# A change to a kernel

A Trainium2 kernel in raw Bass. Each change is traced through the code before it is run; then its result is given, and at the end why.

## The kernel

This version passes the check below. Parts that the changes do not touch are left out, as marked.

~~~python
import math
from contextlib import ExitStack
import concourse.bass as bass
from concourse import mybir
F32 = mybir.dt.float32
F16 = mybir.dt.float16
BF16 = mybir.dt.bfloat16
I32 = mybir.dt.int32
ALU = mybir.AluOpType
ACT = mybir.ActivationFunctionType
AX_X = mybir.AxisListType.X
SUM = bass.bass_isa.ReduceOp.add
P = 128
# ... lines 14 to 23 left out
EXP, TOPK, HID = 8, 4, 1024
HC = HID // P
SLOTS = 256
SB = SLOTS // P
BLOCKS = (TOPK * B * N + EXP * (P - 1)) // P
FULL = (BLOCKS - EXP) // SB
ETILES = FULL + BLOCKS - SB * FULL
# ... lines 31 to 34 left out
INIT_SLOTS = P
CAP = B * N
REC = 16
RING = 8
ROWS = B * N + TRASH
FLAT = XH * KEYS
FCH = -(-FLAT // P)
ROW = 2 * C
LN_EPS = 1e-5
MASKED = -1e30
XSCALE = 64.0
WTARGET = 2.0 ** 14
ROOT_BIAS = 2.0 ** 64
PER = N * B // P
HTARGET = 2.0 ** 10
LOGIT0 = 1024 - 512 - XPC * KEYS
CONST_STEPS = 25 + 3 * FCH + TOPK + EXP
IDENT_MADE, ONES_MADE = 2, 3
PIECES = 4
ROUTE_STEPS = 16
HALVES = 2
HT = TB // HALVES
KG = 4
EXPONENT = 0x7F800000
SPAN = [(c * P // KEYS, -(-min((c + 1) * P, FLAT) // KEYS)) for c in range(FCH)]
SPAN_MAX = max(b - a for a, b in SPAN)
# ... lines 61 to 67 stand in the diff
    b, i = divmod(s, TB + 1)
    return TB * b + i if 0 <= b < B and i < TB else None
def chain_tile(s, d):
    return first_tile(s - (TB + 1) - d)
# ... lines 72 to 80 stand in the diff
        return [(b, t // HT, t % HT)]
    if b == B - 1 and t < HT // 2:
        return [(b, 0, 2 * t), (b, 0, 2 * t + 1)]
    return []
def bank_uses():
    tr, sm, big = {}, {}, {}
    def use(table, *key):
        table[key] = len(table)
    for w in range(4):
        for o in range(CC):
            use(tr, "w", w, o)
    use(tr, "x", 0)
    for half in range(CC):
        use(sm, "cv", half)
    for s in range(STEPS):
        a, after = first_tile(s), first_tile(s + 1)
        c0, c1, c2, c3, c4 = (chain_tile(s, d) for d in range(5))
        b, i = divmod(s - TB - 2, TB + 1)
        if i == 0 and 0 <= b < B:
            for c in range(CC):
                use(sm, "kt", b, c)
        if c1 is not None:
            use(tr, "z", c1)
        if c0 is not None:
            use(tr, "q", c0)
        if a is not None:
# ... lines 107 to 113 left out
        if split_piece(s) is not None:
            use(sm, "nm", split_piece(s))
# ... lines 116 to 130 left out
            use(sm, "rt", c4)
        if closing(s) is not None:
            for c in range(CC):
                use(sm, "st", closing(s), c)
        for half in range(HALVES):
            b, i = divmod(s - HALF_STEPS[half], TB + 1)
            if i == 1 and 0 <= b < B:
                use(sm, "pos", b, half)
    use(sm, "cnt")
    return tr, sm, big
TR, SM, BIG = bank_uses()
BIG_ORDER = list(BIG)
def layer_kernel(nc, x, ctx, mask, Wq, bq, Wk, bk, Wv, bv, Wo, bo, ln_g, ln_b, xb, router, up, down, out):
    rows = nc.dram_tensor("token_rows", [ROWS, ROW // 2], F32, kind="Internal").ap()
    acc = nc.dram_tensor("token_sums", [ROWS, C], F32, kind="Internal").ap()
    slots = nc.dram_tensor("slot_records", [EXP * CAP, REC], I32, kind="Internal").ap()
    with ExitStack() as all_:
        def keep(name, shape, dt):
            return all_.enter_context(nc.sbuf_tensor(name, shape, dt))
        k = {
            "wu": keep("w_up", [P, EXP, 2, CC, HID], F16),
            "wd": keep("w_down", [P, EXP, 2, HC, C], F16),
            "wpow": keep("w_pow", [P, 2 * EXP], F32),
            "counted": keep("counted", [P, EXP, HT + 1], F32),
            "ident": keep("ident", [P, P], F32),
            "ones": keep("ones", [P, P], F32),
# ... lines 157 to 163 stand in the diff
def attention(nc, k, rows, acc, slots, x, ctx, mask, Wq, bq, Wk, bk, Wv, bv, Wo, bo, ln_g, ln_b, xb, router, up, down):
    st = ExitStack()
    with st:
        def sb(name, shape, dt=F32):
            return st.enter_context(nc.sbuf_tensor(name, shape, dt))
        def ps(name, shape, dt=F32):
            return st.enter_context(nc.psum_tensor(name, shape, dt))
        def sem(name):
            return st.enter_context(nc.semaphore(name))
        ident, ones, nhalf, counted = k["ident"], k["ones"], k["nhalf"], k["counted"]
        QK = sb("QK", [P, TB, 2 * C])
        V = sb("V", [P, TB, CC, P + 1])
        XA = sb("XA", [P, 2, C])
        XRES = sb("XRES", [P, 2, C])
        Z = sb("Z", [P, C])
        X1 = sb("X1", [P, 3, C])
        X2 = sb("X2", [P, 3, C])
        XR = sb("XR", [P, 2, ROW], F16)
        wqkv = sb("wqkv", [P, CC, 3 * C])
        woT = sb("woT", [P, CC, C])
        bias = sb("bias", [P, 3 * C])
        cvec = sb("cvec", [P, C])
        xT = sb("xinT", [P, CC, P])
        qT = sb("qT", [P, CC, P])
        zT = sb("zT", [P, CC, P])
        x1T = sb("x1T", [P, CC, P])
# ... lines 190 to 228 left out
        before = sb("before", [P, P])
# ... lines 230 to 240 left out
        wcl = sb("wcl", [P, 1])
        wrp = sb("wrp", [P, 1])
        wsc = sb("wsc", [P, 1])
        trans = [ps(f"trans{i}", [P, 4, P]) for i in range(2)]
        small = [ps(f"small{i}", [P, 512]) for i in range(2)]
        big = [ps(f"big{i}", [P, 1024]) for i in range(2)]
        w_nat = QK[:, :, :].rearrange("p t c -> p (t c)")[:, 0:4 * CC * C].rearrange("p (w o c) -> p w o c", w=4, o=CC)
        slots_init = k["wu"][:, 0].rearrange("p s c h -> p (s c h)").bitcast(I32).rearrange("p (s w) -> p s w", w=REC)
        zeros = k["wu"][:, 1].rearrange("p s c h -> p (s c h)").bitcast(F32)[:, 0:C]
        spare = QK[:, :, :].rearrange("p t c -> p (t c)")
        carved = [0]
        def carve(*shape):
            n = math.prod(shape)
            at = spare[:, carved[0]:carved[0] + n]
            carved[0] += n
            return at.rearrange("p (a b) -> p a b", b=shape[1]) if len(shape) == 2 else at
        steps, cmpt, tiles, endt, start, first = carve(PER), carve(EXP, PER), carve(EXP), carve(EXP), carve(EXP), carve(EXP)
        blocks, endb, startb = carve(EXP), carve(EXP), carve(EXP)
        expert_slot, iof, io, expi = carve(EXP), carve(ETILES), carve(ETILES).bitcast(I32), carve(EXP).bitcast(I32)
        past, hot, parts = carve(ETILES, EXP + 1), carve(ETILES, EXP), carve(ETILES, EXP)
        inv, fac, slot_sum, te = carve(2 * EXP), carve(3, EXP), carve(ETILES), carve(ETILES)
        made, table_step = sem("made"), sem("table_step")
        setup_loaded, setup_loaded2 = sem("setup_loaded"), sem("setup_loaded2")
        consts, zeros_ready, zeros_stored = sem("consts"), sem("zeros_ready"), sem("zeros_stored")
        slots_made, slots_cleared = sem("slots_made"), sem("slots_cleared")
        xa_loaded = [sem(f"xa_loaded{i}") for i in range(2)]
        xres_loaded = [sem(f"xres_loaded{i}") for i in range(2)]
# ... lines 268 to 274 stand in the diff
        lnbb_ready, woT_ready = sem("lnbb_ready"), sem("woT_ready")
        mask_step, mask_ready = sem("mask_step"), sem("mask_ready")
        kv_ready, qm_ready, qs_ready, qe_ready, kmx_ready = (
            sem("kv_ready"), sem("qm_ready"), sem("qs_ready"), sem("qe_ready"), sem("kmx_ready"))
        kdown_ready, state_ready = sem("kdown_ready"), sem("state_ready")
        kdiag_ready, ks_ready, ke_ready, rst_ready = sem("kdiag_ready"), sem("ks_ready"), sem("ke_ready"), sem("rst_ready")
        rden_ready, xc_ready = sem("rden_ready"), sem("xc_ready")
        stat_ready = [sem(f"stat_ready{i}") for i in range(3)]
        mv_ready = [sem(f"mv_ready{i}") for i in range(3)]
        ve_ready = [sem(f"ve_ready{i}") for i in range(3)]
        rstd_ready = [sem(f"rstd_ready{i}") for i in range(3)]
        z_ready, x1_ready, x2_ready = sem("z_ready"), sem("x1_ready"), sem("x2_ready")
        xm_ready, xmb_ready, p_ready, xr8_ready, r2_ready = (
            sem("xm_ready"), sem("xmb_ready"), sem("p_ready"), sem("xr8_ready"), sem("r2_ready"))
        hi_ready, lo_ready = sem("hi_ready"), sem("lo_ready")
        route_step, le_shift, le_ready, counted_ready = sem("route_step"), sem("le_shift"), sem("le_ready"), sem("counted_ready")
        records_step, records_ready = sem("records_step"), sem("records_ready")
        wsq_ready, wstep, wsc_ready, whi_ready, w_split = (
            sem("wsq_ready"), sem("wstep"), sem("wsc_ready"), sem("whi_ready"), sem("w_split"))
        x_in = x.rearrange("b (t p) c -> (b t) p c", p=P)
        rows_out = rows[0:B * N, :].rearrange("(t p) r -> t p r", p=P)
        acc_out = acc[0:B * N, :].rearrange("(t p) c -> t p c", p=P)
        up_in = up.rearrange("e (c p) h -> e p c h", p=P)
        down_in = down.rearrange("e (c p) d -> e p c d", p=P)
        def tr_bank(key):
            return trans[TR[key] % 2]
        def sm_bank(key):
            return small[SM[key] % 2]
        def big_bank(key):
# ... lines 304 to 310 stand in the diff
        def _(sp):
            for w, mat in enumerate((Wq, Wk, Wv, Wo)):
                sp.dma_start(w_nat[:, w, :, :], mat.rearrange("(o p) c -> p o c", p=P)).then_inc(setup_loaded, 16)
                if w < 2:
                    sp.dma_start(XA[:, w, :], x_in[w]).then_inc(xa_loaded[w], 16)
            for w, vec in enumerate((bq, bk, bv)):
                sp.dma_start(bias[:, w * C:(w + 1) * C], vec.partition_broadcast(P)).then_inc(setup_loaded2, 16)
            sp.dma_start(cvec[:, :], bo.partition_broadcast(P)).then_inc(setup_loaded2, 16)
            sp.dma_start(bcol[:, :], xb.partition_broadcast(P)).then_inc(setup_loaded2, 16)
            sp.dma_start(gb[:, 0, :], ln_g.rearrange("(c p) -> p c", p=P), allow_slow_non_contiguous=True).then_inc(setup_loaded2, 16)
            sp.dma_start(gb[:, 1, :], ln_b.rearrange("(c p) -> p c", p=P), allow_slow_non_contiguous=True).then_inc(setup_loaded2, 16)
            sp.dma_start(rw[:, :, :], router.rearrange("(c p) e -> p c e", p=P)).then_inc(setup_loaded2, 16)
            def load_input(g):
                sp.wait_ge(tr_ready, TR["x", g - 2] + 1)
                sp.dma_start(XA[:, g % 2, :], x_in[g]).then_inc(xa_loaded[g % 2], 16)
            def load_residual(g):
                if g >= 2:
                    sp.wait_ge(sm_free, SM["wo", g - 2] + 1)
                sp.dma_start(XRES[:, g % 2, :], x_in[g]).then_inc(xres_loaded[g % 2], 16)
            def load_context(b):
                if b >= 1:
                    sp.wait_ge(sm_ready, SM["kt", b - 1, CC - 1] + 1)
                    sp.wait_ge(mask_ready, b)
                sp.dma_start(ctx_sb[:, :], ctx[b, :, 0:C]).then_inc(ctx_loaded, 16)
                sp.dma_start(mint[:, :], mask[b:b + 1, :]).then_inc(mask_loaded, 16)
            def load_values(b):
                if b == 0:
                    sp.wait_ge(consts, CONST_STEPS)
                else:
                    sp.wait_ge(sm_ready, SM["pv", TB * b - 1] + 1)
                for c, p, h, key, n in SEGMENTS:
                    sp.dma_start(vx[p:p + n, c, h - SPAN[c][0], 0:XD], ctx[b, key:key + n, C + h * XD:C + (h + 1) * XD]).then_inc(vx_loaded, 16)
            def clear_memory():
                sp.wait_ge(zeros_ready, 1)
                for j in range(SB):
                    at = slice(B * N + j * P, B * N + (j + 1) * P)
                    sp.dma_start(rows[at, :], zeros).then_inc(zeros_stored, 16)
                    sp.dma_start(acc[at, :], zeros).then_inc(zeros_stored, 16)
                sp.wait_ge(slots_made, 2)
                for i in range(EXP * CAP // (P * INIT_SLOTS)):
                    sp.dma_start(slots[i * P * INIT_SLOTS:(i + 1) * P * INIT_SLOTS, :].rearrange("(p s) w -> p s w", p=P), slots_init
                                 ).then_inc(slots_cleared, 16)
            def load_piece(n):
# ... lines 354 to 363 stand in the diff
                sp.wait_ge(hi_ready, g + 1)
                sp.wait_ge(lo_ready, g + 1)
                sp.dma_start(rows_out[g], XR[:, g % 2, :].bitcast(F32)).then_inc(rows_stored[g % 2], 16)
            for s in range(STEPS):
                g = first_tile(s + 2)
                if g is not None and g >= 2:
                    load_input(g)
                g = chain_tile(s + 1, 1)
                if g is not None:
                    load_residual(g)
                b, i = divmod(s - TB, TB + 1)
                if i == 0 and 0 <= b < B:
# ... lines 376 to 385 stand in the diff
            for i in range(3):
                sp.wait_ge(acc_stored[i], 16 * len(range(i, NT, 3)))
            for i in range(2):
                sp.wait_ge(rows_stored[i], 16 * len(range(i, NT, 2)))
        @block.gpsimd
        def _(pool):
            n = [0]
            def done(ins):
                n[0] += 1
                ins.then_inc(consts, 1)
                pool.wait_ge(consts, n[0])
            done(pool.memset(ident[:, :], 0.0))
            done(pool.affine_select(out=ident[:, :], in_=ident[:, :], compare_op=ALU.not_equal, fill=1.0,
                                    base=0, pattern=[[-1, P]], channel_multiplier=1))
            done(pool.memset(ones[:, :], 1.0))
            done(pool.memset(V[:, :, :, P:P + 1], 1.0))
            pool.memset(zeros, 0.0).then_inc(zeros_ready, 1)
            done(pool.memset(slots_init[:, :, :], 0))
            pool.iota(slots_init[:, :, 0:1].rearrange("p s w -> p (s w)"), pattern=[[1, INIT_SLOTS]], base=0, channel_multiplier=INIT_SLOTS).then_inc(slots_made, 1)
            done(pool.memset(nhalf[:, :], -0.5))
            done(pool.memset(one16[:, :], 1.0))
            done(pool.memset(vx[:, :, :, :], 0.0))
            for c, (h0, h1) in enumerate(SPAN):
                col = vx[:, c, 0:h1 - h0, XD]
                done(pool.memset(col, 1.0))
                done(pool.affine_select(out=col, in_=col, compare_op=ALU.is_ge, fill=0.0, base=c * P - h0 * KEYS,
# ... lines 412 to 453 left out
            def mask_row(b):
                pool.wait_ge(mask_loaded, 16 * (b + 1))
# ... lines 456 to 467 left out
            for s in range(STEPS):
# ... lines 469 to 486 left out
                b, i = divmod(s - TB - 1, TB + 1)
                if i == 0 and 0 <= b < B:
                    mask_row(b)
                if s == STEPS - 2:
                    pool.wait_ge(tr_ready, TR["q", NT - 1] + 1)
                    pool.iota(io[:, :], pattern=[[1, ETILES]], base=0, channel_multiplier=0).then_inc(made, 1)
                    pool.iota(expi[:, :], pattern=[[CAP, EXP]], base=0, channel_multiplier=0).then_inc(made, 1)
                    pool.memset(past[:, :, 0:1], 1.0).then_inc(made, 1)
                    pool.wait_ge(made, 1)
                    pool.tensor_copy(iof[:, :], io[:, :]).then_inc(made, 1)
                    pool.wait_ge(made, 2)
                    pool.tensor_copy(expert_slot[:, :], expi[:, :]).then_inc(made, 1)
            for t in range(HT):
                scatter(B - 1, HALVES - 1, t * TOPK, TOPK)
            for half in range(HALVES):
                pool.wait_ge(scattered[half], 16 * HT * TOPK * B)
        @block.scalar
        def _(act):
            for w in range(4):
                for o in range(CC):
                    act.wait_ge(tr_ready, TR["w", w, o] + 1)
                    dst = wqkv[:, :, w * C + o * P:w * C + (o + 1) * P] if w < 3 else woT[:, :, o * P:(o + 1) * P]
                    act.activation(dst, tr_bank(("w", w, o))[:, 0:CC, :], ACT.Copy).then_inc(tr_copied, 1)
            def copy_turned(dst, kind, g, scale=1.0):
                act.wait_ge(tr_ready, TR[kind, g] + 1)
                act.activation(dst[:, :, :], tr_bank((kind, g))[:, 0:CC, :], ACT.Copy, scale=scale).then_inc(tr_copied, 1)
            def copy_probs(kind, g):
                rows_, at, n = (P, 0, 4) if kind == "pa" else (FLAT - 4 * P, 4, 1)
                act.wait_ge(tr_ready, TR[kind, g] + 1)
                if g >= 1:
                    act.wait_ge(sm_ready, SM["pv", g - 1] + 1)
                act.activation(pT[0:rows_, at:at + n, :], tr_bank((kind, g))[0:rows_, 0:n, :], ACT.Copy).then_inc(tr_copied, 1)
            def high_place(n):
# ... lines 520 to 526 stand in the diff
                act.activation(high_place(n), staging(n), ACT.Copy, scale=wsc[:, 0:1]).then_inc(whi_ready, 1)
            def shares(b, half):
                act.wait_ge(le_shift, HALVES * b + half + 1)
                at = slice(HT * half, HT * (half + 1))
                act.activation(le[:, at, :], le[:, at, :], ACT.Exp).then_inc(le_ready, 1)
            copy_turned(xT, "x", 0)
            for s in range(STEPS):
                a, after = first_tile(s), first_tile(s + 1)
                c0, c1, c2, c3, c4 = (chain_tile(s, d) for d in range(5))
                if c1 is not None:
                    copy_turned(zT, "z", c1)
                if c0 is not None:
                    copy_turned(qT, "q", c0)
                if a is not None:
                    act.wait_ge(big_ready, BIG["qkv", a] + 1)
                    if a >= TB:
                        act.wait_ge(sm_ready, SM["st", a // TB - 1, CC - 1] + 1)
                    src = big_bank(("qkv", a))
                    act.activation(QK[:, a % TB, C:2 * C], src[:, 0:C], ACT.Copy).then_inc(kv_ready, 1)
                    act.activation(V[:, a % TB, :, 0:P], src[:, C:2 * C].rearrange("p (c d) -> p c d", c=CC), ACT.Copy).then_inc(kv_ready, 1)
                if c2 is not None:
                    copy_turned(x1T, "x1", c2, XD ** -0.5)
                if after is not None:
                    copy_turned(xT, "x", after)
                for half in range(HALVES):
                    b, i = divmod(s - HALF_STEPS[half] - 1, TB + 1)
                    if i == 0 and 0 <= b < B:
                        shares(b, half)
# ... lines 555 to 563 stand in the diff
                b = closing(s)
                if b is not None:
                    for q in range(KG):
                        act.wait_ge(ks_ready, KG * b + q + 1)
                        at = slice(q * TB // KG, (q + 1) * TB // KG)
                        act.activation(QK[:, at, C:2 * C], QK[:, at, C:2 * C], ACT.Exp).then_inc(ke_ready, 1)
                if c4 is not None:
                    act.wait_ge(x2_ready, c4 + 1)
                    if c4 >= 2:
                        act.wait_ge(rows_stored[c4 % 2], 16 * (c4 // 2))
                    act.activation(XR[:, c4 % 2, 0:C], X2[:, c4 % 3, :], ACT.Copy, scale=XSCALE).then_inc(hi_ready, 1)
                    copy_turned(x2T, "x2", c4)
# ... lines 576 to 583 stand in the diff
                dve.wait_ge(sm_ready, SM[key] + 1)
                return sm_bank(key)
            dve.wait_ge(setup_loaded2, 16 * 8)
            dve.wait_ge(consts, ONES_MADE)
            for c in range(CC):
                dve.tensor_scalar(kdiag[:, c, :], ones[:, :], gb[:, 1, c:c + 1], None, ALU.mult).then_inc(lnbb_ready, 1)
            for c in range(CC):
                cv = small_wait(("cv", c))
                dve.tensor_tensor(cvec[:, c * P:(c + 1) * P], cv[:, 0:P], cvec[:, c * P:(c + 1) * P], ALU.add).then_inc(sm_free, 1)
            for c in range(CC):
                dve.tensor_scalar(woT[:, c, :], woT[:, c, :], gb[:, 0, c:c + 1], None, ALU.mult).then_inc(woT_ready, 1)
            def scale(n):
                at = k["wpow"][:, n:n + 1]
                norm2 = small_wait(("nm", n))
                dve.tensor_scalar(wcl[:, :], norm2[:, 0:1], 1e-30, None, ALU.max).then_inc(sm_free, 1)
                dve.wait_ge(sm_free, SM["nm", n] + 1)
                dve.tensor_scalar(wcl[:, :].bitcast(I32), wcl[:, :].bitcast(I32), 1, EXPONENT, ALU.logical_shift_right, ALU.bitwise_and).then_inc(wstep, 1)
                dve.wait_ge(wstep, 3 * n + 1)
                dve.tensor_scalar(at, wcl[:, :], ROOT_BIAS, None, ALU.mult).then_inc(wstep, 1)
                dve.wait_ge(wstep, 3 * n + 2)
                dve.reciprocal(wrp[:, :], at).then_inc(wstep, 1)
                dve.wait_ge(wstep, 3 * n + 3)
                dve.tensor_scalar(wsc[:, :], wrp[:, :], WTARGET, None, ALU.mult).then_inc(wsc_ready, 1)
            def split_low(n):
                wt = (k["wu"], k["wd"])[n % 2]
                at = wt[:, n // 2, :, :, :].rearrange("p s c h -> p s (c h)")
                dve.wait_ge(whi_ready, n + 1)
                dve.scalar_tensor_tensor(out=at[:, 1, :], in0=staging(n), scalar=wsc[:, 0:1], in1=at[:, 0, :],
                                         op0=ALU.mult, op1=ALU.subtract).then_inc(w_split, 1)
            def sums(kind, g, src):
                dve.bn_stats(stat[:, kind, g % 2, :], src).then_inc(stat_ready[kind], 1)
# ... lines 615 to 625 left out
            def take_qkv(g):
                i = g % TB
                src = big_bank(("qkv", g))
                dve.wait_ge(big_ready, BIG["qkv", g] + 1)
                dve.tensor_tensor(QK[:, i, 0:C], src[:, 2 * C:3 * C], bias[:, 0:C], ALU.add).then_inc(big_free, 1)
# ... lines 631 to 641 left out
            def key_maximum(b):
# ... lines 643 to 645 left out
                for c in range(CC):
                    dve.tensor_scalar(kdiag[:, c, :], ident[:, :], km2[:, c:c + 1], None, ALU.mult).then_inc(kdiag_ready, 1)
# ... lines 648 to 725 left out
            def tile_tables():
# ... lines 727 to 747 left out
                done(dve.tensor_reduce(tiles[:, :], cmpt[:, :, 1:PER:2], AX_X, ALU.add))
                done(dve.tensor_tensor_scan(endt[:, :], ones[:, 0:EXP], tiles[:, :], 0.0, ALU.mult, ALU.add))
                done(dve.tensor_tensor(start[:, :], endt[:, :], tiles[:, :], ALU.subtract))
                done(dve.tensor_scalar(endt[:, :], endt[:, :], float(FULL), None, ALU.min))
                done(dve.tensor_scalar(start[:, :], start[:, :], float(FULL), None, ALU.min))
                done(dve.tensor_tensor(tiles[:, :], endt[:, :], start[:, :], ALU.subtract))
                done(dve.scalar_tensor_tensor(out=blocks[:, :], in0=tiles[:, :], scalar=-float(SB), in1=blocks[:, :], op0=ALU.mult, op1=ALU.add))
                done(dve.tensor_tensor_scan(endb[:, :], ones[:, 0:EXP], blocks[:, :], 0.0, ALU.mult, ALU.add))
                done(dve.tensor_tensor(startb[:, :], endb[:, :], blocks[:, :], ALU.subtract))
                done(dve.tensor_tensor(past[:, 0:FULL, 1:EXP + 1], iof[:, 0:FULL].unsqueeze(2).to_broadcast([P, FULL, EXP]),
                                       endt[:, :].unsqueeze(1).to_broadcast([P, FULL, EXP]), ALU.is_ge))
                done(dve.tensor_tensor(past[:, FULL:ETILES, 1:EXP + 1], iof[:, 0:ETILES - FULL].unsqueeze(2).to_broadcast([P, ETILES - FULL, EXP]),
                                       endb[:, :].unsqueeze(1).to_broadcast([P, ETILES - FULL, EXP]), ALU.is_ge))
                done(dve.tensor_reduce(te[:, :], past[:, :, 1:EXP], AX_X, ALU.add))
                done(dve.tensor_tensor(hot[:, :, :], past[:, :, 0:EXP], past[:, :, 1:EXP + 1], ALU.subtract))
                done(dve.scalar_tensor_tensor(out=first[:, :], in0=start[:, :], scalar=-float(SLOTS), in1=expert_slot[:, :], op0=ALU.mult, op1=ALU.add))
                done(dve.scalar_tensor_tensor(out=expert_slot[:, :], in0=tiles[:, :], scalar=float(SLOTS), in1=expert_slot[:, :], op0=ALU.mult, op1=ALU.add))
                done(dve.scalar_tensor_tensor(out=expert_slot[:, :], in0=startb[:, :], scalar=-float(P), in1=expert_slot[:, :], op0=ALU.mult, op1=ALU.add))
                for at, base, size in ((slice(0, FULL), first, SLOTS), (slice(FULL, ETILES), expert_slot, P)):
                    n_at = at.stop - at.start
                    done(dve.tensor_tensor(parts[:, at, :], hot[:, at, :], base[:, :].unsqueeze(1).to_broadcast([P, n_at, EXP]), ALU.mult))
                    done(dve.tensor_reduce(slot_sum[:, at], parts[:, at, :], AX_X, ALU.add))
                    done(dve.scalar_tensor_tensor(out=k["tile_slot"][:, at], in0=iof[:, 0:n_at], scalar=float(size), in1=slot_sum[:, at], op0=ALU.mult, op1=ALU.add))
                done(dve.tensor_copy(k["tile_expert"][:, :], te[:, :]))
                for f, dst in enumerate((k["up_scale"], k["h_scale"], k["y_scale"])):
                    done(dve.tensor_tensor(parts[:, :, :], hot[:, :, :], fac[:, f, :].unsqueeze(1).to_broadcast([P, ETILES, EXP]), ALU.mult))
                    done(dve.tensor_reduce(dst[:, :], parts[:, :, :], AX_X, ALU.add))
# ... lines 775 to 782 stand in the diff
                    key_blocks(b)
                if s == TB:
                    dve.wait_ge(consts, CONST_STEPS)
                if close is not None:
                    key_maximum(close)
                if c4 is not None:
                    moments(2, c4)
                if a is not None:
                    take_qkv(a)
                if piece is not None:
                    scale(piece)
                if c0 is not None:
                    o = small_wait(("out", c0))[:, 0:CC * (P + HPC)].rearrange("p (c m) -> p c m", c=CC)
                    rd = rden[:, c0 % 2, :].rearrange("p (c h) -> p c h", c=CC)
                    dve.reciprocal(rd, o[:, :, P:P + HPC]).then_inc(rden_ready, 1)
                if c0 is not None:
                    dve.wait_ge(rden_ready, c0 + 1)
                    dve.tensor_tensor(Z[:, :].rearrange("p (c h d) -> p c h d", c=CC, h=HPC),
                                      o[:, :, 0:P].rearrange("p c (h d) -> p c h d", h=HPC),
                                      rd.unsqueeze(3).to_broadcast([P, CC, HPC, LD]), ALU.mult).then_inc(sm_free, 1)
                if c1 is not None:
                    y = small_wait(("wo", c1))
                    dve.wait_ge(xc_ready, c1 + 1)
                    if c1 >= 3:
                        dve.wait_ge(r2_ready, c1 - 2)
                    dve.tensor_tensor(X1[:, c1 % 3, :], y[:, 0:C], XRES[:, c1 % 2, :], ALU.add).then_inc(sm_free, 1)
                if c0 is not None:
# ... lines 810 to 843 left out
                if c4 is not None:
                    dve.wait_ge(hi_ready, c4 + 1)
                    dve.wait_ge(x2_ready, c4 + 1)
                    dve.scalar_tensor_tensor(out=XR[:, c4 % 2, C:2 * C], in0=X2[:, c4 % 3, :], scalar=XSCALE, in1=XR[:, c4 % 2, 0:C],
                                             op0=ALU.mult, op1=ALU.subtract).then_inc(lo_ready, 1)
                if c3 is not None:
                    dve.wait_ge(xr8_ready, c3 + 1)
                    if c3 >= 3:
                        dve.wait_ge(acc_stored[c3 % 3], 16 * (c3 // 3))
                    dve.tensor_tensor(X2[:, c3 % 3, :].rearrange("p (h d) -> p h d", h=XH), o[:, :, 0:XD],
                                      xr8[:, c3 % 2, :].unsqueeze(2).to_broadcast([P, XH, XD]), ALU.mult).then_inc(sm_free, 1)
                if c4 is not None:
                    lg8 = small_wait(("rt", c4))
                    dve.tensor_copy(L[:, c4 % TB, :], lg8[:, 0:EXP]).then_inc(sm_free, 1)
                if close is not None:
                    build_state(close)
                if piece is not None:
                    split_low(piece)
                for half in range(HALVES):
                    b, i = divmod(s - HALF_STEPS[half], TB + 1)
                    if i == 0 and 0 <= b < B:
                        choose(b, half)
                    if i == 1 and 0 <= b < B:
                        gates(b, half)
                if c3 is not None:
                    dve.wait_ge(r2_ready, c3 + 1)
# ... lines 870 to 877 stand in the diff
        @block.tensor
        def _(pe):
            def turn_into(key):
                pe.wait_ge(tr_copied, TR[key] - 1)
                return tr_bank(key)
            def turn(kind, g, src):
                dst = turn_into((kind, g))
                for c in range(CC):
                    ins = pe.transpose(dst[:, c, :], src[:, c * P:(c + 1) * P], ident[:, :])
                ins.then_inc(tr_ready, 1)
            def small_into(key):
                pe.wait_ge(sm_free, SM[key] - 1)
                return sm_bank(key)
            def big_into(key):
                if BIG[key] >= 2:
                    pe.wait_ge(big_free, BIG[key] - 1)
                    kind, g = BIG_ORDER[BIG[key] - 2]
                    if kind == "qkv":
                        pe.wait_ge(kv_ready, 2 * (g + 1))
                return big_bank(key)
            pe.wait_ge(consts, IDENT_MADE)
            pe.wait_ge(setup_loaded, 16 * 4)
            for w in range(4):
                for o in range(CC):
                    use = TR["w", w, o]
                    if use >= 2:
                        pe.wait_ge(tr_copied, use - 1)
                    for c in range(CC):
                        ins = pe.transpose(trans[use % 2][:, c, :], w_nat[:, w, o, c * P:(c + 1) * P], ident[:, :])
# ... lines 907 to 916 left out
            for s in range(STEPS):
                a, after = first_tile(s), first_tile(s + 1)
                c0, c1, c2, c3, c4 = (chain_tile(s, d) for d in range(5))
                close = closing(s)
                b, i = divmod(s - TB - 2, TB + 1)
                if i == 0 and 0 <= b < B:
                    pe.wait_ge(ctx_loaded, 16 * (b + 1))
                    for c in range(CC):
                        pe.transpose(small_into(("kt", b, c))[:, 0:KEYS], ctx_sb[:, c * P:(c + 1) * P], ident[0:KEYS, 0:KEYS]).then_inc(sm_ready, 1)
                if c1 is not None:
                    pe.wait_ge(z_ready, c1 + 1)
                    turn("z", c1, Z[:, :])
                if c0 is not None:
                    pe.wait_ge(qe_ready, c0 + 1)
                    turn("q", c0, QK[:, c0 % TB, 0:C])
                if a is not None:
                    pe.wait_ge(tr_copied, TR["x", a] + 1)
                    dst = big_into(("qkv", a))
                    for c in range(CC):
                        pe.matmul(dst[:, 0:2 * C], xT[:, c, :], wqkv[:, c, C:3 * C], start=(c == 0), stop=(c == CC - 1))
                    for c in range(CC):
                        ins = pe.matmul(dst[:, 2 * C:3 * C], xT[:, c, :], wqkv[:, c, 0:C], start=(c == 0), stop=(c == CC - 1))
                    ins.then_inc(big_ready, 1)
                if close is not None:
                    pe.wait_ge(kmx_ready, TB * (close + 1))
                    dst = small_into(("km", close))
# ... lines 943 to 950 stand in the diff
                    pe.wait_ge(x1_ready, c2 + 1)
                    turn("x1", c2, X1[:, c2 % 3, :])
                if after is not None:
                    pe.wait_ge(xa_loaded[after % 2], 16 * (after // 2 + 1))
                    turn("x", after, XA[:, after % 2, :])
                if c0 is not None:
                    pe.wait_ge(tr_copied, TR["q", c0] + 1)
                    if c0 % TB == 0:
                        pe.wait_ge(state_ready, CC * (c0 // TB + 1))
                    dst = small_into(("out", c0))
                    for c in range(CC):
                        ins = pe.matmul(dst[:, c * (P + HPC):(c + 1) * (P + HPC)], qT[:, c, :], state[:, c, :], start=True, stop=True)
                    ins.then_inc(sm_ready, 1)
                if c1 is not None:
                    pe.wait_ge(tr_copied, TR["z", c1] + 1)
                    if c1 == 0:
                        pe.wait_ge(woT_ready, CC)
                    dst = small_into(("wo", c1))
                    for c in range(CC):
                        ins = pe.matmul(dst[:, 0:C], zT[:, c, :], woT[:, c, :], start=(c == 0), stop=(c == CC - 1))
                    ins.then_inc(sm_ready, 1)
                if c3 is not None:
                    pe.wait_ge(p_ready, c3 + 1)
                    flat = pr[:, :, :].rearrange("p h k -> p (h k)")
                    for kind, chunks in (("pa", range(4)), ("pb", range(4, FCH))):
                        dst = turn_into((kind, c3))
                        for c in chunks:
                            n = min(P, FLAT - c * P)
                            ins = pe.transpose(dst[0:n, c % 4, :], flat[:, c * P:c * P + n], ident[:, :])
# ... lines 980 to 995 left out
                if c3 is not None:
                    pe.wait_ge(tr_copied, TR["pb", c3] + 1)
                    if c3 % TB == 0:
                        pe.wait_ge(vx_loaded, 16 * len(SEGMENTS) * (c3 // TB + 1))
# ... lines 1000 to 1025 left out
                for half in range(HALVES):
                    b, i = divmod(s - HALF_STEPS[half], TB + 1)
# ... lines 1028 to 1033 left out
def experts(nc, k, rows, acc, slots, out):
    st = ExitStack()
    with st:
        def sb(name, shape, dt=F32):
            return st.enter_context(nc.sbuf_tensor(name, shape, dt))
        def ps(name, shape, dt=F32):
            return st.enter_context(nc.psum_tensor(name, shape, dt))
        def sem(name):
            return st.enter_context(nc.semaphore(name))
        rec = sb("rec", [P, RING, SB, REC], I32)
        xg = sb("xg", [P, 2, SB, ROW // 2])
        xT = sb("xT", [P, 2, 2 * CC, SLOTS], F16)
        h = sb("h", [P, UBANKS, GRP * SLOTS])
        hh = sb("hh", [P, 2, HC, SLOTS], F16)
        hl = sb("hl", [P, 2, HC, SLOTS], F16)
# ... lines 1049 to 1094 left out
        def _(sp):
# ... lines 1096 to 1100 left out
            def turned_rows(t):
# ... lines 1102 to 1104 left out
                for j in range(parts(t)):
                    sp.dma_start_transpose(xT[:, t % 2, :, j * P:(j + 1) * P], xg[:, t % 2, j, :].bitcast(F16)).then_inc(xt_loaded[t % 2], 16)
            for t in range(4):
                records(t)
            for t in range(ETILES):
                turned_rows(t)
                if t + 4 < ETILES:
                    records(t + 4)
            for t in (ETILES - 2, ETILES - 1):
# ... lines 1114 to 1122 left out
        def _(pool):
# ... lines 1124 to 1141 left out
            for t in range(3, ETILES):
                gather(t)
                result(t - 3)
            for t in range(ETILES - 3, ETILES):
# ... lines 1146 to 1157 left out
        def _(pe):
# ... lines 1159 to 1175 left out
            def down_products(t, e):
                pe.wait_ge(hl_ready, groups_to(t))
                w = k["wd"][:, bass.ds(e, 1), :, :, :].rearrange("p e s c d -> p (e s) c d")
# ... lines 1179 to 1190 left out
            for t in range(1, ETILES):
# ... lines 1192 to 1195 left out
            down_products(ETILES - 1, before)
        @block.scalar
        def _(act):
# ... lines 1199 to 1213 left out
            for t in range(1, ETILES):
                gelus(t)
                results(t - 1)
            results(ETILES - 1)
# ... lines 1218 to 1222 left out
        def _(dve):
            def gates(t):
# ... lines 1225 to 1227 left out
                dve.tensor_scalar(gate[:, t % 2, 0:parts(t)], rec[:, t % RING, 0:parts(t), 1].bitcast(F32), k["y_scale"][:, t:t + 1], None, ALU.mult).then_inc(gate_ready, 1)
            def halves(t):
                if t >= 2:
                    dve.wait_ge(down_ready, parts_to(t - 2))
                for g, use in enumerate(groups(t)):
# ... lines 1233 to 1236 left out
                    dve.tensor_scalar(hi, hf, k["h_scale"][:, t:t + 1], None, ALU.mult).then_inc(hh_ready, 1)
                    dve.wait_ge(hh_ready, use + 1)
                    dve.scalar_tensor_tensor(out=lo, in0=hf, scalar=k["h_scale"][:, t:t + 1], in1=hi, op0=ALU.mult, op1=ALU.subtract).then_inc(hl_ready, 1)
# ... lines 1240 to 1242 left out
            for t in range(1, ETILES):
                halves(t)
                if t + 1 < ETILES:
# ... lines 1246 to 1267 left out
def kernel(**inputs):
# ... lines 1269 to 1274 left out
    for name in _INS:
        a = _np.ascontiguousarray(inputs[name])
        arrays[f"in_{name}_dram"] = a
        args.append(nc.dram_tensor(f"in_{name}_dram", a.shape, _mybir.dt.from_np(a.dtype), kind="ExternalInput").ap())
    for i, (shape, dtype) in enumerate(_OUTS):
        dt = _mybir.dt.from_np(_np.dtype(dtype))
        args.append(nc.dram_tensor(f"out_{i}_dram", shape, dt, kind="ExternalOutput").ap())
# ... lines 1282 to 1284 left out
~~~

## The check

Each version is built for the chip and then run in the instruction-level simulator with its race detector on. The run must end, and the outputs must be finite and agree with the reference within bounds. A version can fail by a data race, a semaphore race, a deadlock, NaN or inf, wrong values, a read of memory that it has not written, or a refusal by the build. The simulator fills memory that was never written with NaN and refuses most reads of bytes that still belong to an earlier tile. The race detector takes semaphore waits and drains, with what follows from them, as order. Queue order serves between TensorE's matmuls and transposes, except in the row-tile case below; on another engine it does not order a compute instruction's write after an earlier compute instruction's read, whatever the distance. It also counts as data races, when nothing orders them, two engines on one PSUM bank and 32-partition quadrant, reads included; two matmuls from different row tiles of one tiling mode into one bank and quadrant; and two Pool instructions in which different Q7 cores both read or both write the same 16 partitions, the cores being counted from each operand's start partition. A wait on an engine's compute instruction covers its earlier compute instructions. Most reads of SBUF or PSUM bytes last written under another tensor's name are refused, padding included.

## Change 1, to the kernel above

~~~diff
--- before.py
+++ after.py
@@ -61,7 +61,7 @@
 SEGMENTS = [(c, max(c * P, h * KEYS) - c * P, h, max(c * P, h * KEYS) - h * KEYS,
              min((c + 1) * P, (h + 1) * KEYS) - max(c * P, h * KEYS))
             for c in range(FCH) for h in range(*SPAN[c])]
-FIRST_PIECE = 12
+PIECE_STEPS = [2, 3, 4, 5, 6, 7, 8, 9, 12, 16, 20, 24, 28, 32, 36, 40]
 HALF_STEPS = [TB + 4 + HT * (half + 1) for half in range(HALVES)]
 STEPS = (TB + 1) * (B - 1) + HALF_STEPS[1] + 2
 def first_tile(s):
@@ -72,9 +72,10 @@
 def closing(s):
     b, i = divmod(s, TB + 1)
     return b if b < B and i == TB else None
+def square_piece(s):
+    return PIECE_STEPS.index(s) if s in PIECE_STEPS else None
 def split_piece(s):
-    n, odd = divmod(s - FIRST_PIECE, 2)
-    return n if odd == 1 and 0 <= n < 2 * EXP else None
+    return square_piece(s - 1)
 def record_sends(s):
     b, t = divmod(s - HALF_STEPS[0] - 2, TB + 1)
     if 0 <= b < B - 1 and t < TB:
@@ -157,7 +158,7 @@
             "nhalf": keep("nhalf", [P, TB], F32),
         }
         for name, shape, dt in (("tile_expert", [P, ETILES], I32), ("tile_slot", [P, ETILES], I32), ("up_scale", [P, ETILES], F32),
-                                ("h_scale", [P, ETILES], F32), ("y_scale", [P, ETILES], F32), ("ident16", [P, P], F16)):
+                                ("h_scale", [P, ETILES], F32), ("y_scale", [P, ETILES], F32)):
             k[name] = keep(name, shape, dt)
         attention(nc, k, rows, acc, slots, x, ctx, mask, Wq, bq, Wk, bk, Wv, bv, Wo, bo, ln_g, ln_b, xb, router, up, down)
         experts(nc, k, rows, acc, slots, out)
@@ -268,7 +269,7 @@
         acc_stored = [sem(f"acc_stored{i}") for i in range(3)]
         rows_stored = [sem(f"rows_stored{i}") for i in range(2)]
         scattered = [sem(f"scattered{h}") for h in range(HALVES)]
-        ctx_loaded, mask_loaded, w_loaded, vx_loaded = sem("ctx_loaded"), sem("mask_loaded"), sem("w_loaded"), sem("vx_loaded")
+        ctx_loaded, mask_loaded, w_loaded, vx_loaded = sem("ctx_loaded"), sem("mask_loaded"), [sem(f"w_loaded{i}") for i in range(2)], sem("vx_loaded")
         tr_ready, tr_copied = sem("tr_ready"), sem("tr_copied")
         sm_ready, sm_free = sem("sm_ready"), sem("sm_free")
         big_ready, big_free = sem("big_ready"), sem("big_free")
@@ -304,7 +305,7 @@
             return big[BIG[key] % 2]
         def staging(n):
             if n < 2 * EXP - 1:
-                return k["wd"][:, EXP - 1].rearrange("p s c h -> p (s c h)").bitcast(F32)
+                return k["wd"][:, EXP - 1 - (n % 2 if n < 2 * EXP - 4 else 0)].rearrange("p s c h -> p (s c h)").bitcast(F32)
             return V[:, :, :, :].rearrange("p t c m -> p (t c m)")[:, 0:CC * HID]
         block = st.enter_context(nc.Block())
         @block.sync
@@ -354,10 +355,10 @@
                 if n == 0:
                     sp.wait_ge(zeros_stored, 16 * 2 * SB)
                     sp.wait_ge(slots_cleared, 16 * (EXP * CAP // (P * INIT_SLOTS)))
-                else:
-                    sp.wait_ge(w_split, n)
+                elif n >= 2:
+                    sp.wait_ge(w_split, n - 1 if n < 2 * EXP - 4 else n)
                 src = (up_in, down_in)[n % 2][n // 2]
-                sp.dma_start(staging(n).rearrange("p (c h) -> p c h", c=src.shape[1]), src).then_inc(w_loaded, 16)
+                sp.dma_start(staging(n).rearrange("p (c h) -> p c h", c=src.shape[1]), src).then_inc(w_loaded[n % 2], 16)
             def store_tile(g):
                 sp.wait_ge(x2_ready, g + 1)
                 sp.dma_start(acc_out[g], X2[:, g % 3, :]).then_inc(acc_stored[g % 3], 16)
@@ -376,10 +377,11 @@
                     load_context(b)
                 if i == 2 and 0 <= b < B:
                     load_values(b)
-                if s == 3:
+                if s == 0:
                     clear_memory()
-                if (s + 1 - FIRST_PIECE) % 2 == 0 and 0 <= (s + 1 - FIRST_PIECE) // 2 < 2 * EXP:
-                    load_piece((s + 1 - FIRST_PIECE) // 2)
+                for n in range(2 * EXP):
+                    if s == max(PIECE_STEPS[n] - 1, 0 if n < 2 else PIECE_STEPS[n - 2] + 2):
+                        load_piece(n)
                 g = chain_tile(s, 4)
                 if g is not None:
                     store_tile(g)
@@ -520,7 +522,7 @@
                 wt = (k["wu"], k["wd"])[n % 2]
                 return wt[:, n // 2, 0, :, :].rearrange("p c h -> p (c h)")
             def square_sum(n):
-                act.wait_ge(w_loaded, 16 * (n + 1))
+                act.wait_ge(w_loaded[n % 2], 16 * (n // 2 + 1))
                 act.activation(high_place(n).bitcast(BF16), staging(n), ACT.Square, accum_out=wsq[:, 0:1]).then_inc(wsq_ready, 1)
             def split_high(n):
                 act.wait_ge(wsc_ready, n + 1)
@@ -555,9 +557,8 @@
                 if a is not None:
                     act.wait_ge(qs_ready, a + 1)
                     act.activation(QK[:, a % TB, 0:C], QK[:, a % TB, 0:C], ACT.Exp).then_inc(qe_ready, 1)
-                n, odd = divmod(s - FIRST_PIECE, 2)
-                if odd == 1 and 0 <= n < 2 * EXP:
-                    split_high(n)
+                if split_piece(s) is not None:
+                    split_high(split_piece(s))
                 if c3 is not None:
                     copy_probs("pa", c3)
                     copy_probs("pb", c3)
@@ -576,8 +577,8 @@
                 if c2 is not None:
                     act.wait_ge(big_free, BIG["lg", c2] + 1)
                     act.activation(pr[:, :, :], pr[:, :, :], ACT.Exp).then_inc(p_ready, 1)
-                if odd == 0 and 0 <= n < 2 * EXP:
-                    square_sum(n)
+                if square_piece(s) is not None:
+                    square_sum(square_piece(s))
         @block.vector
         def _(dve):
             def small_wait(key):
@@ -775,8 +776,7 @@
             for s in range(STEPS):
                 a = first_tile(s)
                 c0, c1, c2, c3, c4 = (chain_tile(s, d) for d in range(5))
-                n, odd = divmod(s - FIRST_PIECE, 2)
-                piece = n if odd == 1 and 0 <= n < 2 * EXP else None
+                piece = split_piece(s)
                 close = closing(s)
                 b, i = divmod(s - TB - 2, TB + 1)
                 if i == 0 and 0 <= b < B:
@@ -870,8 +870,7 @@
                     sums(2, c3, X2[:, c3 % 3, :])
                 if s == STEPS - 1:
                     tile_tables()
-                if s == 2:
-                    dve.tensor_copy(k["ident16"][:, :], ident[:, :])
+                if s == 0:
                     dve.wait_ge(slots_made, 1)
                     ids = slots_init[:, :, 0:1].rearrange("p s w -> p (s w)")
                     dve.tensor_scalar(ids, ids, TRASH - 1, B * N, ALU.bitwise_and, ALU.bitwise_or).then_inc(slots_made, 1)
@@ -943,8 +942,8 @@
                     for c in range(CC):
                         ins = pe.transpose(dst[:, c * P:(c + 1) * P], kmx[:, c * P:(c + 1) * P], ident[:, :])
                     ins.then_inc(sm_ready, 1)
-                n, odd = divmod(s - FIRST_PIECE, 2)
-                if odd == 1 and 0 <= n < 2 * EXP:
+                n = split_piece(s)
+                if n is not None:
                     pe.wait_ge(wsq_ready, n + 1)
                     pe.matmul(small_into(("nm", n))[:, 0:1], ones[:, :], wsq[:, 0:1], start=True, stop=True).then_inc(sm_ready, 1)
                 if c2 is not None:
~~~

### Trace

1. Hunks in order.
- `FIRST_PIECE` becomes `PIECE_STEPS`. `square_piece(s)` is the index of s in that list and `split_piece(s)` is `square_piece(s - 1)`; this moves the "nm" uses in SM.
- `ident16` is dropped from `k`, one tensor less.
- `w_loaded` becomes two semaphores.
- `staging(n)` uses wd slot 7 for even n and slot 6 for odd n below 12, slot 7 for n = 12, 13, 14, and V for n = 15.
- `load_piece` waits `w_split` at n-1 for n = 2..11 and at n from 12 on, and increments `w_loaded[n % 2]`.
- `clear_memory` moves from s = 3 to s = 0, and loads follow a new step formula.
- `square_sum` waits `w_loaded[n % 2]` for 16*(n//2+1).
- ACT, DVE and PE take their piece numbers from the helpers.
- DVE loses the ident16 copy, and its TRASH id computation moves to s = 0.

2. Schedule by hand. Loads come at s = max(PIECE_STEPS[n]-1, PIECE_STEPS[n-2]+2). This gives n=0: 1, n=1: 2, n=2: 4, n=3: 5, n=4: 6, n=5: 7, n=6: 8, n=7: 9, n=8: 11, n=9: 15, n=10: 19, n=11: 23, n=12: 27, n=13: 31, n=14: 35, n=15: 39. They rise in n, one per step. Squares come at 2..9, 12, 16, ..., 40 and splits one step later, 3..10, 13, 17, ..., 41. Each piece occurs once.

3. Can the staging slot be overwritten while it is read? Load 2 writes slot 7, last used by piece 0, and waits `w_split` 1. `split_low(0)` increments that and itself waited `whi_ready` 1, so the ACT reads by square and split_high are done too. Load 7 writes slot 6 after `w_split` 6, which covers piece 5. Load 12 uses slot 7 after `w_split` 12. Load 13 uses slot 7 after `w_split` 13, and 14 after 14. No overlap.

4. Do the staging slots meet their final contents? Odd n writes wd slot n//2, so slot 6 is final for piece 13. Its last staged piece is 11. `square_sum(13)` writes slot 6 after `w_loaded[1]` reaches 16*7, and load 13 waited for 13 splits, 11 included. Slot 7 is final for piece 15. Load 15 waited `w_split` 15, so the piece 14 staging has been read. Both close.

5. `w_loaded` counts. For n = 0, 2, 4 the waits on semaphore 0 are 16, 32, 48; for n = 1, 3 on semaphore 1 they are 16, 32. Load n+2 is issued only after `split_low(n)`, hence after ACT passed its wait on load n. Two loads on one semaphore are never in flight together, which is what the Trainium skill's DMA page asks for. n = 15 waits 16*8 and eight odd pieces exist.

6. Piece 15 in V. V has TB*CC*129 elements. C = 256 follows from `slots_init`, whose slot must hold 128 records of 64 bytes. The staging needs 2048 elements, so TB is at least 8. The values of TB and B are left out. The likely shapes are TB=16, B=2 (last closing at 33) and TB=8, B=4 (last closing at 35). Load 15 waits for `split_low(14)`, at DVE step 37, after `build_state(close)` has used the matmuls that read V. ACT's V writes precede its `split_high(14)`. Closed for these shapes.

7. `wsq` is a single column and squares now come in consecutive steps. Is `square_sum(1)` at ACT step 3 ordered after PE's read for piece 0? In that step ACT first runs `split_high(0)`, which waits `wsc_ready` 1. DVE gave that after `small_wait(("nm", 0))`, met by the matmul reading wsq. Ordered.

8. `wsc` is a single column too. DVE `scale(n+1)` writes it after `split_low(n)` read it on the same engine, and queue order does not order that. Formerly load n+1 waited for `w_split` n+1, which chained round to the nm matmul. Now load 1 waits for nothing, so that chain is gone. Is another wait there? `scale(1)` issues its wcl write, incrementing `sm_free`, and then `dve.wait_ge(sm_free, SM["nm", n] + 1)`. That instruction is later on DVE than `split_low(0)`, and a wait on an engine's compute instruction covers its earlier compute instructions. The wsc write comes after it and after three `wstep` waits. ACT's read by `split_high(0)` is covered by `dve.wait_ge(whi_ready, n + 1)` in `split_low(0)`. Closed.

9. wcl and wrp: the wcl reader in `scale(n)` is covered by its `wstep` wait; the wrp reader is the wsc write, covered by the `sm_free` and `wstep` waits of `scale(n+1)` before the reciprocal. The square's scratch in `high_place(n)` and split_high's write there are separated by the wsq_ready, sm_ready and wsc_ready chain.

10. Is `ones` ready for PE at step 3? PE waits only `IDENT_MADE` in print. SM["nm", 0] is 2 after two "cv" uses, so `small_into` waits `sm_free` 1. DVE's cv addition gives that after `dve.wait_ge(consts, ONES_MADE)`. Ordered by that chain.

11. Bank order. From 13 on, new splits fall on odd steps, all splits before as well. Steps 3 to 10 add nm beside qkv, but with TB=8 beside km instead at 8, and also beside kt at 10. PE runs kt, km, nm; DVE runs key_blocks, key_maximum, scale. Old odd steps already met such pairs (17, 19). Lines 107 to 113 are left out, but the relative place of nm is not edited.

12. Setup. SP at s = 0 issues `load_input(2)`, then waits `slots_made` 2. DVE gives the second increment at the end of step 0 after Pool's early iota. DVE step 0 needs qkv 0 from PE, and XA tiles 0 and 1 were loaded before the loop. No cycle. At s = 1, load 0 waits for zeros and slots to be stored, so wu slots 0 and 1 are free before square 0 or square 2 writes them.

13. Deadlock in the dense part. SP step 4: load 2 needs DVE step 3. That needs ACT `split_high(0)`, PE nm 0 and square 0, fed by load 0 at SP step 1. PE step 3 turns tile 4, loaded at SP step 2. SP step 5: load 3 needs split 1 at DVE step 4, fed by load 1 at SP step 2. ACT squares piece 3 at the end of step 5. SP step 9: load 7 needs split 5 at DVE step 8, and tile 11 needs PE step 8. All point backwards. Load 15 needs step 37.

14. `ident16`: no printed line reads it, and the experts turn rows with `dma_start_transpose`. The left-out PE lines cannot be checked. The removed copy carried no increment. The one added semaphore is small against the 256 on the core, of which some are reserved.

15. No fault follows from the printed lines. The riskiest access is DVE's overwrite of `wsc` one step after `split_low`, closed by the `sm_free` wait inside `scale`. What remains is unseen readers and the exact TB and B. The forecast is that the version passes.

Verdict before the run: it passes the check (chance of passing: 88 in 100).

### Result

The version passed the check. It also gave the right result on a Trainium2 chip.

## Why change 1 passed

A near version failed with a semaphore race:

~~~text
SemaphoreRace: Activation (I-1642) waits for semaphore $122 w_loaded >= 16, which can be met by SP (I-80) (incremented it to 16) and also by SP (I-83) (incremented it to 32): on hardware the wait may pass after either.
~~~

From that version to this one:

~~~diff
--- before.py
+++ after.py
@@ -270,5 +270,5 @@
         rows_stored = [sem(f"rows_stored{i}") for i in range(2)]
         scattered = [sem(f"scattered{h}") for h in range(HALVES)]
-        ctx_loaded, mask_loaded, w_loaded, vx_loaded = sem("ctx_loaded"), sem("mask_loaded"), sem("w_loaded"), sem("vx_loaded")
+        ctx_loaded, mask_loaded, w_loaded, vx_loaded = sem("ctx_loaded"), sem("mask_loaded"), [sem(f"w_loaded{i}") for i in range(2)], sem("vx_loaded")
         tr_ready, tr_copied = sem("tr_ready"), sem("tr_copied")
         sm_ready, sm_free = sem("sm_ready"), sem("sm_free")
@@ -359,5 +359,5 @@
                     sp.wait_ge(w_split, n - 1 if n < 2 * EXP - 4 else n)
                 src = (up_in, down_in)[n % 2][n // 2]
-                sp.dma_start(staging(n).rearrange("p (c h) -> p c h", c=src.shape[1]), src).then_inc(w_loaded, 16)
+                sp.dma_start(staging(n).rearrange("p (c h) -> p c h", c=src.shape[1]), src).then_inc(w_loaded[n % 2], 16)
             def store_tile(g):
                 sp.wait_ge(x2_ready, g + 1)
@@ -523,5 +523,5 @@
                 return wt[:, n // 2, 0, :, :].rearrange("p c h -> p (c h)")
             def square_sum(n):
-                act.wait_ge(w_loaded, 16 * (n + 1))
+                act.wait_ge(w_loaded[n % 2], 16 * (n // 2 + 1))
                 act.activation(high_place(n).bitcast(BF16), staging(n), ACT.Square, accum_out=wsq[:, 0:1]).then_inc(wsq_ready, 1)
             def split_high(n):
~~~

The change makes two weight loads overlap. `elif n >= 2:` lets load 1 go out with no wait on load 0. From load 2 to load 11, `sp.wait_ge(w_split, n - 1 if n < 2 * EXP - 4 else n)` asks only that piece n-2 is split, so as far as this wait goes load n-1 may still be in flight.

With one counter this breaks. The near version's message says that Activation's `w_loaded >= 16` can be met by SP I-80 or by SP I-83. These are likely loads 0 and 1, since that wait is `16 * (n + 1)` at n = 0. `square_sum(0)` could then read staging that has not landed.

The passing version increments `w_loaded[n % 2]` and waits for `16 * (n // 2 + 1)`. Two loads on one semaphore are n and n+2. Load n+2 waits for `split_low(n)`, which follows `split_high(n)` through `whi_ready`, and ACT issues that after its wait on load n. Each value therefore has one source.

The kernel before the change kept one counter safely because load n waited for `w_split` to reach n.

The deciding rule is behind the message: a wait must not be met by an increment that it did not count, unless that increment is ordered after the wait or after the increments that the wait counted. The Trainium skill's DMA page agrees: one semaphore per in-flight slot, since the DMA engines finish independently.

The trace in hindsight. Step 5 decided it: it pairs the loads by parity and shows that n and n+2 never overlap on one semaphore. The load steps in 2, the staging slots in 3 and 4, and `SM["nm", 0]` = 2 in 10 recount as written.

Step 6 rests on guessed TB and B and on the left-out body of `build_state`. Step 11 rests on left-out lines, as does step 14 for readers of `ident16`. In step 13 "tile 11" fits TB = 16; with TB = 8 the load at SP step 9 is tile 10, and PE step 8 still releases it.

The pass settles these doubts for the real shapes in the simulator, and the chip run gave the right result. Step 8's `wsc` order is not tested by the near version.

To carry over. When a change lets a second DMA start before the first one's consumer has passed its wait, and that wait does not count the second, check that the two do not count on one semaphore, unless the second is ordered after the first one's increment. With alternating semaphores, check that load n+2 waits for something that follows the consumer's wait on load n, or follows load n's own increment.
